# A change to a kernel

A Trainium2 kernel in Tile for eight cores. Each change is traced through the code before it is run; then its result is given, and at the end why.

## The inputs

From the reference program:

~~~python
kernel_name = 'mk_xattn_ffn_d1_seqx_r4_8b3185'
~~~

The reference program's inputs, by name, type and shape, before any split over the cores:

~~~text
x: bfloat16 [4, 512, 512]
ctx_512: bfloat16 [4, 512, 128]
L0_xattn_q_norm_w: bfloat16 [512]
L0_xattn_k_norm_w: bfloat16 [128]
L0_xattn_w_out: bfloat16 [512, 512]
L0_ffn_w_router: bfloat16 [512, 128]
L0_ffn_w_gate: bfloat16 [512, 2048]
L0_ffn_w_up: bfloat16 [512, 2048]
L0_ffn_w_down: bfloat16 [256, 512]
L0_ffn_amplitudes: bfloat16 [128, 8, 2]
L0_ffn_expert_scale: bfloat16 [128]
L0_ffn_shared_w_gate: bfloat16 [512, 512]
L0_ffn_shared_w_up: bfloat16 [512, 512]
L0_ffn_shared_w_down: bfloat16 [512, 512]
~~~

## The kernel

This version passes the check below.

~~~python
from contextlib import ExitStack
import ml_dtypes
import numpy as np
import concourse.bass as bass
from concourse import mybir
from concourse.libnrt import PhysicalAddress, logical_to_physical_core_id
from concourse.replica_groups import get_dma_mask_from_physical
BF = mybir.dt.bfloat16
F32 = mybir.dt.float32
ALU = mybir.AluOpType
ACT = mybir.ActivationFunctionType
P = 128
GROUP = [list(range(8))]
E = mybir.EngineType
BOUND2 = 75.0**2
ARRIVAL = (0, 2, 1, 3)
def input_shard_spec():
    return {
        "x": (("core_a", "core_b"), None, None),
        "ctx_512": (("core_a", "core_b"), None, None),
    }
def _tables():
    inv = 1.0 / 10000.0 ** (np.arange(0, 32, 2, dtype=np.float32) / 32.0)
    f = np.outer(np.arange(512, dtype=np.float32), inv)
    cos = np.concatenate([np.cos(f), np.cos(f)], -1)
    sin = np.concatenate([-np.sin(f), np.sin(f)], -1)
    q = np.zeros((2, P, 257), np.float32)
    i = np.arange(64)
    for h in range(2):
        for j in range(2):
            t = 2 * (128 * j + np.arange(P)) + h
            q[h, :, j * 64 : j * 64 + 32] = cos[t]
            q[h, :, j * 64 + 32 : j * 64 + 64] = sin[t]
        q[h, :, 256] = 2 * np.arange(P) + h
        q[h, :, 128:192] = np.where(2 * i[None, :] + h >= np.arange(P)[:, None], 0.0, -1e30)
    k = np.zeros((P, 256 + 128), np.float32)
    for kt in range(4):
        t = 128 * kt + np.arange(P)
        k[:, kt * 64 : kt * 64 + 32] = cos[t]
        k[:, kt * 64 + 32 : kt * 64 + 64] = sin[t]
    k[:, 256:] = np.eye(P)
    return q.astype(ml_dtypes.bfloat16), k.astype(ml_dtypes.bfloat16)
def kernel(tc, ins, outs):
    nc = tc.nc
    V, S, G, T, SP = nc.vector, nc.scalar, nc.gpsimd, nc.tensor, nc.sync
    out = outs[0]
    qt_np, kt_np = _tables()
    qtab = nc.inline_tensor(qt_np, name="qtab")
    ktab = nc.inline_tensor(kt_np, name="ktab")
    itab = nc.inline_tensor(np.tile(np.arange(256, dtype=np.float32), (P, 1)).astype(ml_dtypes.bfloat16), name="itab")
    pid = SP.partition_id()
    par = pid & 1
    with (
        tc.tile_pool(name="const", bufs=1) as cst,
        tc.tile_pool(name="w", bufs=1) as wp,
        tc.tile_pool(name="work", bufs=2) as wk,
        tc.tile_pool(name="ps", bufs=2, space=bass.MemoryType.PSUM) as pp,
    ):
        ctx = cst.tile([P, 4, P], BF, name="ctx")
        S.dma_start(out=ctx[:], in_=ins["ctx_512"][0].rearrange("(k p) c -> p k c", p=P))
        wkn = cst.tile([P, P], BF, name="wkn")
        S.dma_start(out=wkn[:], in_=ins["L0_xattn_k_norm_w"][:].unsqueeze(0).to_broadcast([P, P]))
        kc = cst.tile([P, 384], BF, name="kc")
        S.dma_start(out=kc[:], in_=ktab[:, :])
        wq = cst.tile([P, 512], BF, name="wq")
        S.dma_start(out=wq[:], in_=ins["L0_xattn_q_norm_w"][:].unsqueeze(0).to_broadcast([P, 512]))
        x = cst.tile([P, 2, 512], BF, name="x")
        xv = ins["x"][0].rearrange("(j p two) c -> two p j c", two=2, p=P)
        for j in range(2):
            SP.dma_start(out=x[:, j], in_=xv[bass.ds(par, 1)].squeeze(0)[:, j])
        qc = cst.tile([P, 257], BF, name="qc")
        SP.dma_start(out=qc[:], in_=qtab[bass.ds(par, 1)].squeeze(0))
        wr = wp.tile([P, 4, P], BF, name="wr")
        SP.dma_start(out=wr[:], in_=ins["L0_ffn_w_router"].rearrange("(a p) c -> p a c", p=P))
        wo = wp.tile([P, 4, 512], BF, name="wo")
        SP.dma_start(out=wo[:], in_=ins["L0_xattn_w_out"].rearrange("(a p) c -> p a c", p=P))
        amp = cst.tile([P, 16], BF, name="amp")
        G.dma_start(out=amp[:], in_=ins["L0_ffn_amplitudes"].rearrange("e k t -> e (k t)"))
        esc = cst.tile([P, 1], BF, name="esc")
        G.dma_start(out=esc[:], in_=ins["L0_ffn_expert_scale"][:].unsqueeze(1))
        def wload(name, lo, hi, tname):
            t = wp.tile([P, 4, hi - lo], BF, name=tname)
            SP.dma_start(out=t[:], in_=ins[name].rearrange("(a p) c -> p a c", p=P)[:, :, lo:hi])
            return t
        sg = wload("L0_ffn_shared_w_gate", 0, 512, "sg")
        su = wload("L0_ffn_shared_w_up", 0, 512, "su")
        wg, wu = [], []
        for f in range(4):
            wg.append(wload("L0_ffn_w_gate", f * 512, f * 512 + 512, f"wg{f}"))
            wu.append(wload("L0_ffn_w_up", f * 512, f * 512 + 512, f"wu{f}"))
        sd = wp.tile([P, 4, 512], BF, name="sd")
        SP.dma_start(out=sd[:], in_=ins["L0_ffn_shared_w_down"].rearrange("(a p) c -> p a c", p=P))
        wd = wp.tile([P, 2, 512], BF, name="wd")
        SP.dma_start(out=wd[:], in_=ins["L0_ffn_w_down"].rearrange("(a p) c -> p a c", p=P))
        iot = cst.tile([P, 256], BF, name="iot")
        SP.dma_start(out=iot[:], in_=itab[:, :])
        ident = kc[:, 256:384]
        nhalf = cst.tile([P, 4], F32, name="nhalf")
        V.memset(nhalf[:], -0.5)
        va = cst.tile([P, 4, 4, 33], BF, name="va")
        V.memset(va[:, :, :, 32:33], 1.0)
        warm = cst.tile([P, 512], BF, name="warm")
        V.memset(warm[:], 0.0)
        ph = [cst.tile([P, 2, 4, P], BF, name=f"ph{i}") for i in range(2)]
        for t in ph:
            V.memset(t[:], 0.0)
        kss = cst.tile([P, 4], F32, name="kss")
        junk = wk.tile([P, 512], BF, name="junk")
        rk = cst.tile([P, 4], F32, name="rk")
        kw = wk.tile([P, 4, 4, 32], BF, name="kw")
        kr = cst.tile([P, 4, P], BF, name="kr")
        kT = cst.tile([P, 512], BF, name="kT")
        kcos = kc[:, 0:256].rearrange("p (k s d) -> p k s d", k=4, s=2)
        kn2 = cst.tile([P, 4], F32, name="kn2")
        junk2 = wk.tile([P, 512], BF, name="junk2")
        def rope(src, dst, cos, sin, tag, eng=V):
            a, b = src.shape[1], src.shape[2]
            t1 = wk.tile([P, a, b, 32], BF, name=f"r1{tag}")
            t2 = wk.tile([P, a, b, 32], BF, name=f"r2{tag}")
            V.tensor_tensor(t1[:], src[:], cos.unsqueeze(2).to_broadcast([P, a, b, 32]), ALU.mult)
            yield
            eng.tensor_tensor(t2[:, :, :, 0:16], src[:, :, :, 16:32], sin[:, :, 0:16].unsqueeze(2).to_broadcast([P, a, b, 16]), ALU.mult)
            eng.tensor_tensor(t2[:, :, :, 16:32], src[:, :, :, 0:16], sin[:, :, 16:32].unsqueeze(2).to_broadcast([P, a, b, 16]), ALU.mult)
            yield
            if a == 1:
                t1v, t2v = (t[:].rearrange("p a (g n) d -> p (a g) n d", g=4) for t in (t1, t2))
            else:
                t1v, t2v = t1[:], t2[:]
            V.tensor_tensor(dst, t1v, t2v, ALU.add)
        def key_rope():
            V.tensor_tensor(kw[:].rearrange("p a b c -> p a (b c)"), ctx[:], wkn[:].unsqueeze(1).to_broadcast([P, 4, P]), ALU.mult)
            for kt in range(4):
                S.activation(junk[:, kt * P : kt * P + P], ctx[:, kt, :], ACT.Square, scale=P**-0.5, accum_out=kss[:, kt : kt + 1])
            ropes = rope(kw, kr[:].rearrange("p a (b c) -> p a b c", b=4), kcos[:, :, 0, :], kcos[:, :, 1, :], "k", G)
            next(ropes)
            next(ropes)
            for kt in range(4):
                S.activation(junk2[:, 0:P], kw[:, kt].rearrange("p b c -> p (b c)"), ACT.Square, accum_out=kn2[:, kt : kt + 1])
            yield
            for _ in ropes:
                pass
            kps = pp.tile([P, 512], BF, name="kps", tag="f", bufs=4)
            for kt in range(4):
                T.transpose(kps[:, kt * P : kt * P + P], kr[:, kt, :], ident)
            S.copy(kT[:], kps[:])
            yield
        def key_scale():
            V.tensor_scalar(kss[:], kss[:], 1e-5, 32.0, ALU.add, ALU.mult)
            G.tensor_tensor(rk[:], kss[:], nhalf[:], ALU.pow)
        qT = [cst.tile([P, 4, P], BF, name=f"qT{j}") for j in range(2)]
        def query(j):
            st = wk.tile([P, 6], F32, name="st")
            mv = wk.tile([P, 2], F32, name="mv")
            V.bn_stats(st[:], x[:, j, :])
            V.bn_aggr(mv[:], st[:])
            rq = wk.tile([P, 1], F32, name="rq")
            vv = wk.tile([P, 1], F32, name="vv")
            V.tensor_scalar(vv[:], mv[:, 1:2], 1.0 + 1e-5, 1e-10, ALU.mult, ALU.add)
            G.tensor_tensor(rq[:], vv[:], nhalf[:, 0:1], ALU.pow)
            yield
            qw = wk.tile([P, 1, 16, 32], BF, name="qw")
            V.scalar_tensor_tensor(qw[:].rearrange("p a b c -> p (a b c)"), x[:, j, :], mv[:, 0:1], wq[:], ALU.subtract, ALU.mult)
            qr = wk.tile([P, 4, 4, 32], BF, name="qr")
            qtb = qc[:, j * 64 : j * 64 + 64].rearrange("p (a s d) -> p a s d", a=1, s=2)
            ropes = rope(qw, qr[:].rearrange("p n g d -> p g n d"), qtb[:, :, 0, :], qtb[:, :, 1, :], "q")
            next(ropes)
            next(ropes)
            dg = wk.tile([P, P], BF, name="dg")
            V.tensor_scalar(dg[:], ident, rq[:], None, ALU.mult)
            for _ in ropes:
                pass
            yield
            qps = pp.tile([P, 512], F32, name="qps", tag="f", bufs=4)
            for n in range(4):
                T.matmul(qps[:, n * P : n * P + P], lhsT=qr[:, n].rearrange("p g d -> p (g d)"), rhs=dg[:], start=True, stop=True)
            yield
            (S.copy if j == 0 else V.tensor_copy)(qT[j][:].rearrange("p a b -> p (a b)"), qps[:])
            yield
        def gram(j):
            for n in range(4):
                T.matmul(gps_[:, j, :], lhsT=qT[j][:, n, :], rhs=qT[j][:, n, :], start=(n == 0), stop=(n == 3))
        mask = qc[:, 128:256]
        def fill(n):
            wps = pp.tile([P, 512], F32, name="wps", tag="f", bufs=4)
            for _ in range(n):
                T.matmul(wps[:], lhsT=warm[:, 0:P], rhs=warm[:], start=True, stop=True)
        def causal(j, kt, filler=True):
            sp = sps.tile([P, 2, 512], F32, name="sp", tag="s")
            w = 64 if kt == 2 * j + 1 else 128
            if kt >= 2 * j:
                for gi in range(2):
                    T.matmul(sp[:, gi, 0 : 4 * w], lhsT=ident, rhs=mask[:, 0:w].unsqueeze(1).to_broadcast([P, 4, w]), start=True, stop=False)
            elif filler:
                T.matmul(sp[:, 0, :], lhsT=warm[:, 0:P], rhs=warm[:], start=True, stop=True)
            return sp
        def products(j, kt, gp, sp=None, filler=True):
            w = 64 if kt == 2 * j + 1 else 128
            sp = sp or causal(j, kt, filler)
            for gi in range(2):
                g = 2 * gp + gi
                r = slice(32 * g, 32 * g + 32)
                T.matmul(
                    sp[:, gi, 0 : 4 * w],
                    lhsT=kT[r, kt * P : kt * P + P],
                    rhs=qT[j][r, :, P - w : P],
                    start=kt < 2 * j,
                    stop=True,
                )
            return sp
        def exps(j, kt, gp, sp):
            half = kt == 2 * j + 1
            w = 64 if half else 128
            pt = ph[gp] if half else wk.tile([P, 2, 4, P], BF, name="pt", bufs=4)
            S.activation(
                pt[:, :, :, P - w : P],
                sp[:, :, 0 : 4 * w].rearrange("p a (n q) -> p a n q", n=4),
                ACT.Exp,
                scale=rk[:, kt : kt + 1],
            )
            return pt
        def scores(j, kt, gp, sp=None, filler=True):
            return exps(j, kt, gp, products(j, kt, gp, sp, filler))
        def av_tiles():
            return [pp.tile([P, 8, 33], F32, name="av", tag="f", bufs=4) for _ in range(2)]
        def values(j, kt, gp, pt, av):
            for gi in range(2):
                for n in range(4):
                    T.matmul(
                        av[gp][:, gi * 4 + n, :],
                        lhsT=pt[:, gi, n, :],
                        rhs=va[:, kt, 2 * gp + gi, :],
                        start=(kt == 0 and gi == 0 and n == 0),
                        stop=(kt == 2 * j + 1 and gi == 1 and n == 3),
                        skip_group_check=True,
                    )
        def normalised(gp, av, ao):
            rec = wk.tile([P, 8], F32, name="rec")
            V.reciprocal(rec[:], av[gp][:, :, 32])
            V.tensor_tensor(
                ao[:, gp * 256 : gp * 256 + 256].rearrange("p (h d) -> p h d", h=8),
                av[gp][:, :, 0:32],
                rec[:].unsqueeze(2).to_broadcast([P, 8, 32]),
                ALU.mult,
            )
        def transposed(src, nblk, name, eng=None):
            tp = pp.tile([P, 512], BF, name="tp", tag="f", bufs=4)
            for b in range(nblk):
                T.transpose(tp[:, b * P : b * P + P], src[:, b * P : b * P + P], ident)
            dst = wk.tile([P, nblk, P], BF, name=name)
            (eng or S.copy)(dst[:].rearrange("p a b -> p (a b)"), tp[:, 0 : nblk * P])
            return dst
        def w_out_transposed(dst, cts=range(4)):
            for c in cts[::2]:
                wps = pp.tile([P, 2, 512], BF, name="wps", tag="f", bufs=4)
                for i in range(2):
                    for a in range(4):
                        T.transpose(wps[:, i, a * P : a * P + P], wo[:, a, (c + i) * P : (c + i) * P + P], ident)
                yield
                V.tensor_copy(dst[:, c : c + 2, :], wps[:])
        woT = wp.tile([P, 4, 512], BF, name="woT")
        def careful_attention():
            krs = wk.tile([P, 4, P], BF, name="krs", bufs=1)
            V.tensor_tensor(krs[:], kr[:], rk[:].unsqueeze(2).to_broadcast([P, 4, P]), ALU.mult)
            ksT = wk.tile([P, 512], BF, name="ksT", bufs=1)
            kp = pp.tile([P, 512], BF, name="kp", tag="f", bufs=4)
            for kt in range(4):
                T.transpose(kp[:, kt * P : kt * P + P], krs[:, kt, :], ident)
            S.copy(ksT[:], kp[:])
            tq = wk.tile([P, 1], F32, name="tq", bufs=1)
            V.tensor_copy(tq[:], qc[:, 256:257])
            pen = wk.tile([P, 256], F32, name="pen", bufs=1)
            V.tensor_scalar(pen[:], iot[:], tq[:], -1e30, ALU.is_gt, ALU.mult)
            aos = cst.tile([P, 2, 512], BF, name="aos")
            woS = wk.tile([P, 4, 512], BF, name="woS", bufs=1)
            for _ in w_out_transposed(woS):
                pass
            with tc.For_i(0, 4, 1, hint_engines=()) as n:
                for j in range(2):
                    L = 256 * j + 256
                    qn = wk.tile([P, P], BF, name="qn")
                    V.tensor_copy(qn[:], qT[j][:, bass.ds(n, 1), :].rearrange("p a q -> p (a q)"))
                    for g in range(4):
                        r = slice(32 * g, 32 * g + 32)
                        sp = pp.tile([P, 512], F32, name="ssp", tag="f", bufs=4)
                        T.matmul(sp[:, 0:L], lhsT=qn[r, :], rhs=ksT[r, 0:L], start=True, stop=True)
                        V.tensor_tensor(sp[:, L - 256 : L], sp[:, L - 256 : L], pen[:], ALU.add)
                        nm = wk.tile([P, 1], F32, name="snm")
                        V.tensor_reduce(nm[:], sp[:, 0:L], mybir.AxisListType.X, ALU.max, negate=True)
                        pr = wk.tile([P, 512], BF, name="spr")
                        dn = wk.tile([P, 1], F32, name="sdn")
                        S.activation(pr[:, 0:L], sp[:, 0:L], ACT.Exp, bias=nm[:], accum_out=dn[:])
                        V.reciprocal(dn[:], dn[:])
                        pT = transposed(pr, L // P, "spT")
                        op = pp.tile([P, 32], F32, name="sop", tag="f", bufs=4)
                        for kt in range(L // P):
                            T.matmul(op[:], lhsT=pT[:, kt, :], rhs=ctx[:, kt, g * 32 : g * 32 + 32], start=(kt == 0), stop=(kt == L // P - 1))
                        V.tensor_scalar(aos[:, j, bass.ds(n * 32 + g * 128, 32)], op[:], dn[:], None, ALU.mult)
            for j in range(2):
                aT = transposed(aos[:, j], 4, "aT")
                yp = pp.tile([P, 512], F32, name="syp", tag="f", bufs=4)
                for ct in range(4):
                    T.matmul(yp[:], lhsT=aT[:, ct, :], rhs=woS[:, ct, :], start=(ct == 0), stop=(ct == 3))
                V.tensor_tensor(x[:, j, :], yp[:], x[:, j, :], ALU.add)
                V.memset(qT[j][:], 0.0)
            V.memset(va[:, :, :, 0:32], 0.0)
            V.memset(ao0[:], 0.0)
            for t in pts:
                V.memset(t[:], 1.0)
            V.memset(s20[:], 0.0)
        def outproj_in(ao, eng):
            return transposed(ao, 4, "aT", eng)
        def residual(j):
            yp = pp.tile([P, 512], F32, name="yp", tag="f", bufs=4)
            T.matmul(yp[:], lhsT=ident, rhs=x[:, j, :], start=True, stop=False)
            return yp
        def outproj(yp, aT):
            for ct in range(4):
                T.matmul(yp[:], lhsT=aT[:, ct, :], rhs=woT[:, ct, :], start=False, stop=(ct == 3))
            st = wk.tile([P, 6], F32, name="st")
            mv = wk.tile([P, 2], F32, name="mv")
            V.bn_stats(st[:], yp[:])
            V.bn_aggr(mv[:], st[:])
            vv = wk.tile([P, 1], F32, name="vv")
            rs = wk.tile([P, 1], F32, name="rs")
            V.tensor_scalar(vv[:], mv[:, 1:2], 1e-5, None, ALU.add)
            G.tensor_tensor(rs[:], vv[:], nhalf[:, 0:1], ALU.pow)
            return yp, mv, rs
        def normed(yp, mv, rs):
            xn = wk.tile([P, 512], BF, name="xn2")
            V.tensor_scalar(xn[:], yp[:], mv[:, 0:1], rs[:], ALU.subtract, ALU.mult)
            return xn
        def mm4(ps, xT, w, c=slice(0, 512)):
            for ct in range(4):
                T.matmul(ps, lhsT=xT[:, ct, :], rhs=w[:, ct, c], start=(ct == 0), stop=(ct == 3))
        def router_logits(xT, exp=True):
            lp = pp.tile([P, P], F32, name="lp", tag="f", bufs=4)
            mm4(lp[:], xT, wr, slice(0, P))
            t8 = wk.tile([P, 8], F32, name="t8")
            V.max(t8[:], lp[:])
            nm = wk.tile([P, 1], F32, name="nm")
            V.tensor_scalar(nm[:], t8[:, 0:1], -1.0, None, ALU.mult)
            ee = wk.tile([P, P], F32, name="ee")
            zz = wk.tile([P, 1], F32, name="zz")
            if exp:
                S.activation(ee[:], lp[:], ACT.Exp, bias=nm[:], accum_out=zz[:])
            else:
                V.tensor_scalar(nm[:], nm[:], 0.5, None, ALU.mult)
                th = wk.tile([P, P], F32, name="th")
                S.activation(th[:], lp[:], ACT.Tanh, bias=nm[:], scale=0.5)
                dn = wk.tile([P, P], F32, name="dn")
                V.tensor_scalar(dn[:], th[:], -1.0, 1.0, ALU.mult, ALU.add)
                V.reciprocal(dn[:], dn[:])
                V.scalar_tensor_tensor(ee[:], th[:], 1.0, dn[:], ALU.add, ALU.mult, accum_out=zz[:])
            return lp, t8, ee, zz
        def router_top(lp, t8, ee, zz):
            em = wk.tile([P, P], BF, name="em")
            s4 = wk.tile([P, 1], F32, name="s4")
            V.scalar_tensor_tensor(em[:], lp[:], t8[:, 3:4], ee[:], ALU.is_ge, ALU.mult, accum_out=s4[:])
            V.scalar_tensor_tensor(zz[:], zz[:], 1e-8, s4[:], ALU.mult, ALU.add)
            V.reciprocal(zz[:], zz[:])
            return em, zz
        def router_mix(em, zz):
            emT = transposed(em, 1, "emT")
            cp = pp.tile([P, 8], F32, name="cp", tag="f", bufs=4)
            T.matmul(cp[:], lhsT=emT[:, 0, :], rhs=mix[:], start=True, stop=True)
            cc = wk.tile([P, 8], F32, name="cc")
            V.tensor_scalar(cc[:], cp[:], zz[:], None, ALU.mult)
            return cc
        class Ffn:
            def __init__(self, yp, xT):
                self.yp, self.xT, self.acc = yp, xT, None
            def gate(self, w):
                g = gps.tile([P, 512], F32, name="g", tag="g")
                mm4(g[:], self.xT, w)
                self.sl = wk.tile([P, 512], BF, name="sl")
                S.activation(self.sl[:], g[:], ACT.Silu)
            def shared_up(self):
                u = gps.tile([P, 512], F32, name="u", tag="g")
                mm4(u[:], self.xT, su)
                self.sh = wk.tile([P, 512], BF, name="sh")
                V.tensor_tensor(self.sh[:], u[:], self.sl[:], ALU.mult)
            def up(self, f, split=False):
                u = gps.tile([P, 512], F32, name="u", tag="g")
                us = [u, u]
                if split:
                    us[1] = gps.tile([P, 512], F32, name="u", tag="g")
                else:
                    mm4(u[:], self.xT, wu[f])
                pr = wk.tile([P, 512], BF, name="pr", bufs=3)
                for kk in range(2):
                    c = slice(kk * 256, kk * 256 + 256)
                    if split:
                        mm4(us[kk][:, c], self.xT, wu[f], c)
                    V.scalar_tensor_tensor(pr[:, c], us[kk][:, c], self.cc[:, 2 * f + kk : 2 * f + kk + 1], self.sl[:, c], ALU.mult, ALU.mult)
                if f in (0, 3):
                    self.acc, self.prev = pr, self.acc
                else:
                    na = wk.tile([P, 512], BF, name="acc")
                    V.tensor_tensor(na[:], self.acc[:], pr[:], ALU.add)
                    self.acc = na
            def shared_in(self):
                self.shT = transposed(self.sh, 4, "shT")
            def shared_down(self):
                for b in range(4):
                    T.matmul(self.yp[:], lhsT=self.shT[:, b, :], rhs=sd[:, b, :], start=False, stop=False, skip_group_check=True)
            def mix_in(self, src, first, last):
                if first:
                    self.mp = pp.tile([P, 2, P], F32, name="mp", tag="f", bufs=4)
                for kk in range(2):
                    for b in range(2):
                        o = kk * 256 + b * P
                        T.matmul(self.mp[:, b, :], lhsT=src[:, o : o + P], rhs=ident, start=(first and kk == 0 and b == 0), stop=(last and kk == 1 and b == 1), skip_group_check=True)
            def down(self):
                mxT = wk.tile([P, 2, P], BF, name="mxT")
                S.copy(mxT[:], self.mp[:])
                for b in range(2):
                    T.matmul(self.yp[:], lhsT=mxT[:, b, :], rhs=wd[:, b, :], start=False, stop=(b == 1), skip_group_check=True)
            def result(self):
                y = [wk.tile([P, 256], BF, name=f"y{i}") for i in range(2)]
                V.tensor_copy(y[0][:], self.yp[:, 0:256])
                S.copy(y[1][:], self.yp[:, 256:512])
                return y
        ov = out.rearrange("b (j p t) c -> j p b t c", j=2, t=2)
        every = [[cst.tile([P, 2, 512], BF, name=f"every{j}{b}") for b in range(4)] for j in range(2)]
        def route(src, dst):
            ps, pd = (logical_to_physical_core_id(c, 0) for c in (src, dst))
            pa = PhysicalAddress.from_phys(pd)
            return pa.pnc, pa.rid, get_dma_mask_from_physical(ps, pd)
        def gather(ys):
            slots = [t for e in every for t in e]
            with tc.collective(replica_groups=GROUP, shared_outs=[t[:] for t in slots], sems=8) as cc:
                for j, y in enumerate(ys):
                    for arm in tc.SwitchCoreId([E.Pool], n=128):
                        me, base = arm.logical, arm.logical - arm.logical % 8
                        if me == base:
                            if j == 0:
                                cc.wait_entry_barrier(synchronizes=[t[:] for t in slots])
                            for b in ARRIVAL:
                                total = sum(2 * route(base + r, base)[2].bit_count() for r in (2 * b, 2 * b + 1) if r)
                                cc.wait_inc(cc.sems[4 * j + b], total, acquire=[every[j][b][:]])
                        else:
                            tid, rid, mask = route(me, base)
                            b, h = divmod(me - base, 2)
                            for i in range(2):
                                cc.remote_dma(
                                    every[j][b][:, h, i * 256 : i * 256 + 256],
                                    y[i][:],
                                    remote_sem=cc.sems[4 * j + b],
                                    pid=tid,
                                    routing_id=rid,
                                    dma_engine_mask=mask,
                                )
                    with tc.If(pid == 0):
                        for i in range(2):
                            SP.dma_start(out=ov[j, :, 0, 0, i * 256 : i * 256 + 256], in_=y[i][:])
                        SP.dma_start(out=ov[j, :, 0, 1], in_=every[j][0][:, 1])
                        for b in ARRIVAL[1:]:
                            SP.dma_start(out=ov[j, :, b], in_=every[j][b][:])
        pools = ExitStack()
        sps = pools.enter_context(tc.tile_pool(name="sps", bufs=2, space=bass.MemoryType.PSUM))
        with tc.manual_schedule(engines={E.PE, E.Activation, E.DVE}):
            fill(11)
            ks, q0, q1 = key_rope(), query(0), query(1)
            next(ks)
            next(q0)
            key_scale()
            next(ks)
            G.tensor_copy(va[:, :, :, 0:32], ctx[:].rearrange("p k (g d) -> p k g d", g=4))
            sp = [causal(0, 0) for gp in range(2)]
            fill(3)
            next(q0)
            next(q0)
            w0, w2 = w_out_transposed(woT, (0, 1)), w_out_transposed(woT, (2, 3))
            next(w0)
            next(q0)
            next(q1)
            p00 = [scores(0, 0, gp, sp[gp]) for gp in range(2)]
            gps_ = pp.tile([P, 2, P], F32, name="gram", tag="f", bufs=4)
            gram(0)
            fill(1)
            av0 = av_tiles()
            p01 = [scores(0, 1, 0)]
            values(0, 0, 0, p00[0], av0)
            next(q1)
            for _ in w0:
                pass
            next(q1)
            p01.append(scores(0, 1, 1))
            values(0, 0, 1, p00[1], av0)
            next(q1)
            rk2 = cst.tile([P, 4], F32, name="rk2")
            V.tensor_tensor(rk2[:], rk[:], rk[:], ALU.mult)
            V.tensor_tensor(rk2[:], rk2[:], kn2[:], ALU.mult)
            mx2 = cst.tile([P, 2], BF, name="mx2")
            V.tensor_reduce(mx2[:, 1:2], rk2[:], mybir.AxisListType.X, ALU.max)
            q10 = scores(1, 0, 0)
            gram(1)
            V.tensor_reduce(mx2[:, 0:1], gps_[:].rearrange("p a b -> p (a b)"), mybir.AxisListType.X, ALU.max)
            values(0, 1, 0, p01[0], av0)
            bps = pp.tile([1, 2, P], F32, name="bps", tag="f", bufs=4)
            for i in range(2):
                T.matmul(bps[:, i, :], lhsT=mx2[:, i : i + 1], rhs=ident, start=True, stop=True)
            values(0, 1, 1, p01[1], av0)
            q11 = scores(1, 0, 1)
            ao0 = cst.tile([P, 512], BF, name="ao0")
            ao1 = cst.tile([P, 512], BF, name="ao1")
            bmx = cst.tile([1, 2], F32, name="bmx")
            V.tensor_reduce(bmx[:], bps[:], mybir.AxisListType.X, ALU.max)
            safe = cst.tile([1, 1], mybir.dt.int32, name="safe")
            V.tensor_scalar(safe[:], bmx[:, 0:1], bmx[:, 1:2], BOUND2, ALU.mult, ALU.is_le)
            normalised(0, av0, ao0)
            normalised(1, av0, ao0)
            next(w2)
            s20 = products(1, 1, 0)
            pts = [q10, q11]
            for _ in w2:
                pass
            ok = nc.values_load(safe[0:1, 0:1], min_val=0, max_val=1)
            with tc.If(ok == 0, preferred_fallthrough_block=False):
                careful_attention()
            q20 = exps(1, 1, 0, s20)
            aT0 = transposed(ao0, 4, "aT", V.tensor_copy)
            s21 = products(1, 1, 1, filler=False)
            q21 = exps(1, 1, 1, s21)
            yp0 = residual(0)
            av1 = av_tiles()
            values(1, 0, 0, q10, av1)
            values(1, 0, 1, q11, av1)
            a2 = cst.tile([P, 16], F32, name="a2")
            G.tensor_tensor(a2[:], amp[:], amp[:], ALU.mult)
            pk = cst.tile([P, 8], F32, name="pk")
            a2v = a2[:].rearrange("p (k t) -> p k t", t=2)
            V.tensor_tensor(pk[:], a2v[:, :, 0], a2v[:, :, 1], ALU.add)
            psum_ = cst.tile([P, 1], F32, name="psum_")
            V.tensor_reduce(psum_[:], pk[:], mybir.AxisListType.X, ALU.add)
            V.tensor_scalar(psum_[:], psum_[:], 1e-8, None, ALU.add)
            V.reciprocal(psum_[:], psum_[:])
            escf = cst.tile([P, 1], F32, name="escf")
            V.tensor_copy(escf[:], esc[:])
            mix = cst.tile([P, 8], BF, name="mix")
            V.tensor_scalar(mix[:], pk[:], psum_[:], escf[:], ALU.mult, ALU.mult)
            n0 = outproj(yp0, aT0)
            q30 = scores(1, 2, 0)
            values(1, 1, 0, q20, av1)
            q31 = scores(1, 2, 1)
            values(1, 1, 1, q21, av1)
            xn0 = normed(*n0)
            q40 = scores(1, 3, 0)
            values(1, 2, 0, q30, av1)
            xT0 = transposed(xn0, 4, "xT", V.tensor_copy)
            q41 = scores(1, 3, 1)
            pools.close()
            gps = pools.enter_context(tc.tile_pool(name="gps", bufs=4, space=bass.MemoryType.PSUM))
            values(1, 2, 1, q31, av1)
            r0 = router_logits(xT0)
            values(1, 3, 0, q40, av1)
            normalised(0, av1, ao1)
            e0 = router_top(*r0)
            f0 = Ffn(yp0, xT0)
            f0.gate(sg)
            values(1, 3, 1, q41, av1)
            normalised(1, av1, ao1)
            f0.shared_up()
            yp1 = residual(1)
            f0.gate(wg[0])
            f0.cc = router_mix(*e0)
            f0.up(0)
            aT1 = transposed(ao1, 4, "aT")
            f0.gate(wg[1])
            n1 = outproj(yp1, aT1)
            f0.up(1)
            f0.shared_in()
            f0.gate(wg[2])
            xn1 = normed(*n1)
            f0.up(2)
            f0.shared_down()
            xT1 = transposed(xn1, 4, "xT")
            f0.gate(wg[3])
            r1 = router_logits(xT1, exp=False)
            f0.up(3)
            e1 = router_top(*r1)
            f1 = Ffn(yp1, xT1)
            f1.gate(sg)
            f0.mix_in(f0.prev, True, False)
            f1.shared_up()
            f1.cc = router_mix(*e1)
            f0.mix_in(f0.acc, False, True)
            f1.gate(wg[0])
            f0.down()
            f1.up(0)
            y0 = f0.result()
            f1.gate(wg[1])
            f1.shared_in()
            f1.up(1)
            f1.shared_down()
            f1.gate(wg[2])
            f1.up(2)
            f1.gate(wg[3])
            f1.up(3, split=True)
            f1.mix_in(f1.prev, True, False)
            f1.mix_in(f1.acc, False, True)
            f1.down()
            y1 = f1.result()
        gather([y0, y1])
        pools.close()
~~~

## The check

Each version is built for the chip and then run in the instruction-level simulator with its race detector on. The run must end, and the outputs must be finite and agree with the reference within bounds. A version can fail by a data race, a semaphore race, a deadlock, NaN or inf, wrong values, a read of memory that it has not written, or a refusal by the build. The simulator fills memory that was never written with NaN and refuses most reads of bytes that still belong to an earlier tile. Tile gives a tile its slot at its first write; tiles of one tag take their slots in the order in which the code first writes them, while other ready work may be reordered; a deadlock over slots is found when the kernel is built.

## Change 1, to the kernel above

~~~diff
--- before.py
+++ after.py
@@ -24,7 +24,7 @@
     f = np.outer(np.arange(512, dtype=np.float32), inv)
     cos = np.concatenate([np.cos(f), np.cos(f)], -1)
     sin = np.concatenate([-np.sin(f), np.sin(f)], -1)
-    q = np.zeros((2, P, 257), np.float32)
+    q = np.zeros((2, P, 321), np.float32)
     i = np.arange(64)
     for h in range(2):
         for j in range(2):
@@ -32,6 +32,7 @@
             q[h, :, j * 64 : j * 64 + 32] = cos[t]
             q[h, :, j * 64 + 32 : j * 64 + 64] = sin[t]
         q[h, :, 256] = 2 * np.arange(P) + h
+        q[h, :, 257:321] = 2 * i[None, :] + h >= np.arange(P)[:, None]
         q[h, :, 128:192] = np.where(2 * i[None, :] + h >= np.arange(P)[:, None], 0.0, -1e30)
     k = np.zeros((P, 256 + 128), np.float32)
     for kt in range(4):
@@ -68,7 +69,7 @@
         xv = ins["x"][0].rearrange("(j p two) c -> two p j c", two=2, p=P)
         for j in range(2):
             SP.dma_start(out=x[:, j], in_=xv[bass.ds(par, 1)].squeeze(0)[:, j])
-        qc = cst.tile([P, 257], BF, name="qc")
+        qc = cst.tile([P, 321], BF, name="qc")
         SP.dma_start(out=qc[:], in_=qtab[bass.ds(par, 1)].squeeze(0))
         wr = wp.tile([P, 4, P], BF, name="wr")
         SP.dma_start(out=wr[:], in_=ins["L0_ffn_w_router"].rearrange("(a p) c -> p a c", p=P))
@@ -102,8 +103,9 @@
         warm = cst.tile([P, 512], BF, name="warm")
         V.memset(warm[:], 0.0)
         ph = [cst.tile([P, 2, 4, P], BF, name=f"ph{i}") for i in range(2)]
-        for t in ph:
-            V.memset(t[:], 0.0)
+        phv = [t[:].rearrange("p a n q -> p (a n) q") for t in ph]
+        for t in phv:
+            V.memset(t[:, :, 0:64], 0.0)
         kss = cst.tile([P, 4], F32, name="kss")
         junk = wk.tile([P, 512], BF, name="junk")
         rk = cst.tile([P, 4], F32, name="rk")
@@ -160,6 +162,7 @@
             yield
             qw = wk.tile([P, 1, 16, 32], BF, name="qw")
             V.scalar_tensor_tensor(qw[:].rearrange("p a b c -> p (a b c)"), x[:, j, :], mv[:, 0:1], wq[:], ALU.subtract, ALU.mult)
+            yield
             qr = wk.tile([P, 4, 4, 32], BF, name="qr")
             qtb = qc[:, j * 64 : j * 64 + 64].rearrange("p (a s d) -> p a s d", a=1, s=2)
             ropes = rope(qw, qr[:].rearrange("p n g d -> p g n d"), qtb[:, :, 0, :], qtb[:, :, 1, :], "q")
@@ -178,59 +181,60 @@
             yield
         def gram(j):
             for n in range(4):
-                T.matmul(gps_[:, j, :], lhsT=qT[j][:, n, :], rhs=qT[j][:, n, :], start=(n == 0), stop=(n == 3))
+                T.matmul(gram_ps[:, j, :], lhsT=qT[j][:, n, :], rhs=qT[j][:, n, :], start=(n == 0), stop=(n == 3))
         mask = qc[:, 128:256]
         def fill(n):
             wps = pp.tile([P, 512], F32, name="wps", tag="f", bufs=4)
             for _ in range(n):
                 T.matmul(wps[:], lhsT=warm[:, 0:P], rhs=warm[:], start=True, stop=True)
-        def causal(j, kt, filler=True):
+        def causal():
             sp = sps.tile([P, 2, 512], F32, name="sp", tag="s")
-            w = 64 if kt == 2 * j + 1 else 128
-            if kt >= 2 * j:
+            for gi in range(2):
+                T.matmul(sp[:, gi, :], lhsT=ident, rhs=mask.unsqueeze(1).to_broadcast([P, 4, P]), start=True, stop=False)
+            return sp
+        def products(j, kt, gp, sp=None):
+            first = sp is None
+            if first:
+                sp = sps.tile([P, 2, 512], F32, name="sp", tag="s")
+            for gi in range(2):
+                r = slice(64 * gp + 32 * gi, 64 * gp + 32 * gi + 32)
+                T.matmul(sp[:, gi, :], lhsT=kT[r, kt * P : kt * P + P], rhs=qT[j][r, :, :], start=first, stop=True)
+            return sp
+        def half_products(j, gp, preset):
+            kt = 2 * j + 1
+            sp = sps.tile([P, 2, 512], F32, name="sp", tag="s")
+            if preset:
                 for gi in range(2):
-                    T.matmul(sp[:, gi, 0 : 4 * w], lhsT=ident, rhs=mask[:, 0:w].unsqueeze(1).to_broadcast([P, 4, w]), start=True, stop=False)
-            elif filler:
-                T.matmul(sp[:, 0, :], lhsT=warm[:, 0:P], rhs=warm[:], start=True, stop=True)
+                    T.matmul(sp[:, gi, 0:256], lhsT=ident, rhs=mask[:, 0:64].unsqueeze(1).to_broadcast([P, 4, 64]), start=True, stop=False)
+            for gi in range(2):
+                r = slice(64 * gp + 32 * gi, 64 * gp + 32 * gi + 32)
+                T.matmul(sp[:, gi, 0:256], lhsT=kT[r, kt * P : kt * P + P], rhs=qT[j][r, :, 64:P], start=not preset, stop=True)
             return sp
-        def products(j, kt, gp, sp=None, filler=True):
-            w = 64 if kt == 2 * j + 1 else 128
-            sp = sp or causal(j, kt, filler)
-            for gi in range(2):
-                g = 2 * gp + gi
-                r = slice(32 * g, 32 * g + 32)
-                T.matmul(
-                    sp[:, gi, 0 : 4 * w],
-                    lhsT=kT[r, kt * P : kt * P + P],
-                    rhs=qT[j][r, :, P - w : P],
-                    start=kt < 2 * j,
-                    stop=True,
-                )
-            return sp
-        def exps(j, kt, gp, sp):
-            half = kt == 2 * j + 1
-            w = 64 if half else 128
-            pt = ph[gp] if half else wk.tile([P, 2, 4, P], BF, name="pt", bufs=4)
+        def exps(kt, sp):
+            pt = wk.tile([P, 2, 4, P], BF, name="pt", bufs=6)
+            S.activation(pt[:].rearrange("p a n q -> p (a n q)"), sp[:].rearrange("p a c -> p (a c)"), ACT.Exp, scale=rk[:, kt : kt + 1])
+            return pt
+        def half_exps(j, gp, sp):
             S.activation(
-                pt[:, :, :, P - w : P],
-                sp[:, :, 0 : 4 * w].rearrange("p a (n q) -> p a n q", n=4),
+                ph[gp][:, :, :, 64:P],
+                sp[:, :, 0:256].rearrange("p a (n q) -> p a n q", n=4),
                 ACT.Exp,
-                scale=rk[:, kt : kt + 1],
+                scale=rk[:, 2 * j + 1 : 2 * j + 2],
             )
-            return pt
-        def scores(j, kt, gp, sp=None, filler=True):
-            return exps(j, kt, gp, products(j, kt, gp, sp, filler))
+        def hide(pv):
+            V.tensor_tensor(pv, pv, qc[:, 257:321].unsqueeze(1).to_broadcast([P, pv.shape[1], 64]), ALU.mult)
         def av_tiles():
             return [pp.tile([P, 8, 33], F32, name="av", tag="f", bufs=4) for _ in range(2)]
         def values(j, kt, gp, pt, av):
+            half = kt == 2 * j + 1
             for gi in range(2):
                 for n in range(4):
                     T.matmul(
                         av[gp][:, gi * 4 + n, :],
-                        lhsT=pt[:, gi, n, :],
+                        lhsT=ph[gp][:, gi, n, :] if half else pt[:, gi, n, :],
                         rhs=va[:, kt, 2 * gp + gi, :],
                         start=(kt == 0 and gi == 0 and n == 0),
-                        stop=(kt == 2 * j + 1 and gi == 1 and n == 3),
+                        stop=(half and gi == 1 and n == 3),
                         skip_group_check=True,
                     )
         def normalised(gp, av, ao):
@@ -274,6 +278,8 @@
             woS = wk.tile([P, 4, 512], BF, name="woS", bufs=1)
             for _ in w_out_transposed(woS):
                 pass
+            bank = pp.tile([P, 512], F32, name="bank", tag="f", bufs=4)
+            tp, op = bank[:].bitcast(BF), bank[:, 256:288]
             with tc.For_i(0, 4, 1, hint_engines=()) as n:
                 for j in range(2):
                     L = 256 * j + 256
@@ -281,20 +287,21 @@
                     V.tensor_copy(qn[:], qT[j][:, bass.ds(n, 1), :].rearrange("p a q -> p (a q)"))
                     for g in range(4):
                         r = slice(32 * g, 32 * g + 32)
-                        sp = pp.tile([P, 512], F32, name="ssp", tag="f", bufs=4)
-                        T.matmul(sp[:, 0:L], lhsT=qn[r, :], rhs=ksT[r, 0:L], start=True, stop=True)
-                        V.tensor_tensor(sp[:, L - 256 : L], sp[:, L - 256 : L], pen[:], ALU.add)
+                        T.matmul(bank[:, 0:L], lhsT=qn[r, :], rhs=ksT[r, 0:L], start=True, stop=True)
+                        V.tensor_tensor(bank[:, L - 256 : L], bank[:, L - 256 : L], pen[:], ALU.add)
                         nm = wk.tile([P, 1], F32, name="snm")
-                        V.tensor_reduce(nm[:], sp[:, 0:L], mybir.AxisListType.X, ALU.max, negate=True)
+                        V.tensor_reduce(nm[:], bank[:, 0:L], mybir.AxisListType.X, ALU.max, negate=True)
                         pr = wk.tile([P, 512], BF, name="spr")
                         dn = wk.tile([P, 1], F32, name="sdn")
-                        S.activation(pr[:, 0:L], sp[:, 0:L], ACT.Exp, bias=nm[:], accum_out=dn[:])
+                        S.activation(pr[:, 0:L], bank[:, 0:L], ACT.Exp, bias=nm[:], accum_out=dn[:])
                         V.reciprocal(dn[:], dn[:])
-                        pT = transposed(pr, L // P, "spT")
-                        op = pp.tile([P, 32], F32, name="sop", tag="f", bufs=4)
+                        pT = wk.tile([P, 4, P], BF, name="spT")
                         for kt in range(L // P):
-                            T.matmul(op[:], lhsT=pT[:, kt, :], rhs=ctx[:, kt, g * 32 : g * 32 + 32], start=(kt == 0), stop=(kt == L // P - 1))
-                        V.tensor_scalar(aos[:, j, bass.ds(n * 32 + g * 128, 32)], op[:], dn[:], None, ALU.mult)
+                            T.transpose(tp[:, kt * P : kt * P + P], pr[:, kt * P : kt * P + P], ident)
+                        S.copy(pT[:, 0 : L // P, :].rearrange("p a b -> p (a b)"), tp[:, 0:L])
+                        for kt in range(L // P):
+                            T.matmul(op, lhsT=pT[:, kt, :], rhs=ctx[:, kt, g * 32 : g * 32 + 32], start=(kt == 0), stop=(kt == L // P - 1))
+                        V.tensor_scalar(aos[:, j, bass.ds(n * 32 + g * 128, 32)], op, dn[:], None, ALU.mult)
             for j in range(2):
                 aT = transposed(aos[:, j], 4, "aT")
                 yp = pp.tile([P, 512], F32, name="syp", tag="f", bufs=4)
@@ -302,13 +309,15 @@
                     T.matmul(yp[:], lhsT=aT[:, ct, :], rhs=woS[:, ct, :], start=(ct == 0), stop=(ct == 3))
                 V.tensor_tensor(x[:, j, :], yp[:], x[:, j, :], ALU.add)
                 V.memset(qT[j][:], 0.0)
+            V.tensor_copy(yp0[:], x[:, 0, :])
+            stats(yp0, st0)
             V.memset(va[:, :, :, 0:32], 0.0)
-            V.memset(ao0[:], 0.0)
+            for t in av1:
+                V.memset(t[:], 0.0)
             for t in pts:
                 V.memset(t[:], 1.0)
-            V.memset(s20[:], 0.0)
-        def outproj_in(ao, eng):
-            return transposed(ao, 4, "aT", eng)
+            for t in sp1:
+                V.memset(t[:], 0.0)
         def residual(j):
             yp = pp.tile([P, 512], F32, name="yp", tag="f", bufs=4)
             T.matmul(yp[:], lhsT=ident, rhs=x[:, j, :], start=True, stop=False)
@@ -316,16 +325,16 @@
         def outproj(yp, aT):
             for ct in range(4):
                 T.matmul(yp[:], lhsT=aT[:, ct, :], rhs=woT[:, ct, :], start=False, stop=(ct == 3))
-            st = wk.tile([P, 6], F32, name="st")
-            mv = wk.tile([P, 2], F32, name="mv")
+        def stat_tiles():
+            return [wk.tile([P, n], F32, name=f"ln{n}{i}") for i, n in enumerate((6, 2, 1, 1))]
+        def stats(yp, tiles):
+            st, mv, vv, rs = tiles
             V.bn_stats(st[:], yp[:])
             V.bn_aggr(mv[:], st[:])
-            vv = wk.tile([P, 1], F32, name="vv")
-            rs = wk.tile([P, 1], F32, name="rs")
             V.tensor_scalar(vv[:], mv[:, 1:2], 1e-5, None, ALU.add)
             G.tensor_tensor(rs[:], vv[:], nhalf[:, 0:1], ALU.pow)
-            return yp, mv, rs
-        def normed(yp, mv, rs):
+        def normed(yp, tiles):
+            _, mv, _, rs = tiles
             xn = wk.tile([P, 512], BF, name="xn2")
             V.tensor_scalar(xn[:], yp[:], mv[:, 0:1], rs[:], ALU.subtract, ALU.mult)
             return xn
@@ -464,68 +473,85 @@
             next(ks)
             next(q0)
             key_scale()
+            next(q0)
             next(ks)
             G.tensor_copy(va[:, :, :, 0:32], ctx[:].rearrange("p k (g d) -> p k g d", g=4))
-            sp = [causal(0, 0) for gp in range(2)]
-            fill(3)
+            sp = [causal() for gp in range(2)]
+            fill(2)
             next(q0)
             next(q0)
             w0, w2 = w_out_transposed(woT, (0, 1)), w_out_transposed(woT, (2, 3))
             next(w0)
             next(q0)
             next(q1)
-            p00 = [scores(0, 0, gp, sp[gp]) for gp in range(2)]
-            gps_ = pp.tile([P, 2, P], F32, name="gram", tag="f", bufs=4)
+            next(q1)
+            next(q1)
+            p00 = [exps(0, products(0, 0, gp, sp[gp])) for gp in range(2)]
+            gram_ps = pp.tile([P, 2, P], F32, name="gram", tag="f", bufs=4)
             gram(0)
-            fill(1)
-            av0 = av_tiles()
-            p01 = [scores(0, 1, 0)]
-            values(0, 0, 0, p00[0], av0)
+            fill(2)
+            for gp in range(2):
+                half_exps(0, gp, half_products(0, gp, True))
             next(q1)
             for _ in w0:
                 pass
             next(q1)
-            p01.append(scores(0, 1, 1))
-            values(0, 0, 1, p00[1], av0)
-            next(q1)
+            av0 = av_tiles()
+            for gp in range(2):
+                values(0, 0, gp, p00[gp], av0)
+            q10 = exps(0, products(1, 0, 0))
+            gram(1)
+            next(w2)
             rk2 = cst.tile([P, 4], F32, name="rk2")
             V.tensor_tensor(rk2[:], rk[:], rk[:], ALU.mult)
             V.tensor_tensor(rk2[:], rk2[:], kn2[:], ALU.mult)
             mx2 = cst.tile([P, 2], BF, name="mx2")
             V.tensor_reduce(mx2[:, 1:2], rk2[:], mybir.AxisListType.X, ALU.max)
-            q10 = scores(1, 0, 0)
-            gram(1)
-            V.tensor_reduce(mx2[:, 0:1], gps_[:].rearrange("p a b -> p (a b)"), mybir.AxisListType.X, ALU.max)
-            values(0, 1, 0, p01[0], av0)
+            V.tensor_reduce(mx2[:, 0:1], gram_ps[:].rearrange("p a b -> p (a b)"), mybir.AxisListType.X, ALU.max)
+            for gp in range(2):
+                values(0, 1, gp, None, av0)
+            q11 = exps(0, products(1, 0, 1))
+            ao0 = cst.tile([P, 512], BF, name="ao0")
+            ao1 = cst.tile([P, 512], BF, name="ao1")
+            normalised(0, av0, ao0)
+            normalised(1, av0, ao0)
+            for _ in w2:
+                pass
             bps = pp.tile([1, 2, P], F32, name="bps", tag="f", bufs=4)
             for i in range(2):
                 T.matmul(bps[:, i, :], lhsT=mx2[:, i : i + 1], rhs=ident, start=True, stop=True)
-            values(0, 1, 1, p01[1], av0)
-            q11 = scores(1, 0, 1)
-            ao0 = cst.tile([P, 512], BF, name="ao0")
-            ao1 = cst.tile([P, 512], BF, name="ao1")
+            fill(1)
+            aT0 = transposed(ao0, 4, "aT", V.tensor_copy)
+            q20 = exps(1, products(1, 1, 0))
             bmx = cst.tile([1, 2], F32, name="bmx")
             V.tensor_reduce(bmx[:], bps[:], mybir.AxisListType.X, ALU.max)
             safe = cst.tile([1, 1], mybir.dt.int32, name="safe")
             V.tensor_scalar(safe[:], bmx[:, 0:1], bmx[:, 1:2], BOUND2, ALU.mult, ALU.is_le)
-            normalised(0, av0, ao0)
-            normalised(1, av0, ao0)
-            next(w2)
-            s20 = products(1, 1, 0)
-            pts = [q10, q11]
-            for _ in w2:
-                pass
+            yp0 = residual(0)
+            outproj(yp0, aT0)
+            q21 = exps(1, products(1, 1, 1))
+            av1 = av_tiles()
+            values(1, 0, 0, q10, av1)
+            values(1, 0, 1, q11, av1)
+            st0 = stat_tiles()
+            stats(yp0, st0)
+            q30 = exps(2, products(1, 2, 0))
+            s31 = products(1, 2, 1)
+            pts = [q20, q21, q30]
+            sp1 = [s31]
             ok = nc.values_load(safe[0:1, 0:1], min_val=0, max_val=1)
             with tc.If(ok == 0, preferred_fallthrough_block=False):
                 careful_attention()
-            q20 = exps(1, 1, 0, s20)
-            aT0 = transposed(ao0, 4, "aT", V.tensor_copy)
-            s21 = products(1, 1, 1, filler=False)
-            q21 = exps(1, 1, 1, s21)
-            yp0 = residual(0)
-            av1 = av_tiles()
-            values(1, 0, 0, q10, av1)
-            values(1, 0, 1, q11, av1)
+            q31 = exps(2, s31)
+            values(1, 1, 0, q20, av1)
+            xn0 = normed(yp0, st0)
+            hide(q30[:].rearrange("p a n q -> p (a n) q")[:, :, 0:64])
+            values(1, 1, 1, q21, av1)
+            half_exps(1, 0, half_products(1, 0, False))
+            xT0 = transposed(xn0, 4, "xT", V.tensor_copy)
+            values(1, 2, 0, q30, av1)
+            half_exps(1, 1, half_products(1, 1, False))
+            hide(q31[:].rearrange("p a n q -> p (a n) q")[:, :, 0:64])
             a2 = cst.tile([P, 16], F32, name="a2")
             G.tensor_tensor(a2[:], amp[:], amp[:], ALU.mult)
             pk = cst.tile([P, 8], F32, name="pk")
@@ -539,26 +565,18 @@
             V.tensor_copy(escf[:], esc[:])
             mix = cst.tile([P, 8], BF, name="mix")
             V.tensor_scalar(mix[:], pk[:], psum_[:], escf[:], ALU.mult, ALU.mult)
-            n0 = outproj(yp0, aT0)
-            q30 = scores(1, 2, 0)
-            values(1, 1, 0, q20, av1)
-            q31 = scores(1, 2, 1)
-            values(1, 1, 1, q21, av1)
-            xn0 = normed(*n0)
-            q40 = scores(1, 3, 0)
-            values(1, 2, 0, q30, av1)
-            xT0 = transposed(xn0, 4, "xT", V.tensor_copy)
-            q41 = scores(1, 3, 1)
+            r0 = router_logits(xT0)
+            for t in phv:
+                hide(t[:, :, 64:P])
             pools.close()
             gps = pools.enter_context(tc.tile_pool(name="gps", bufs=4, space=bass.MemoryType.PSUM))
             values(1, 2, 1, q31, av1)
-            r0 = router_logits(xT0)
-            values(1, 3, 0, q40, av1)
+            f0 = Ffn(yp0, xT0)
+            f0.gate(sg)
+            values(1, 3, 0, None, av1)
             normalised(0, av1, ao1)
             e0 = router_top(*r0)
-            f0 = Ffn(yp0, xT0)
-            f0.gate(sg)
-            values(1, 3, 1, q41, av1)
+            values(1, 3, 1, None, av1)
             normalised(1, av1, ao1)
             f0.shared_up()
             yp1 = residual(1)
@@ -567,11 +585,13 @@
             f0.up(0)
             aT1 = transposed(ao1, 4, "aT")
             f0.gate(wg[1])
-            n1 = outproj(yp1, aT1)
+            outproj(yp1, aT1)
+            st1 = stat_tiles()
+            stats(yp1, st1)
             f0.up(1)
             f0.shared_in()
             f0.gate(wg[2])
-            xn1 = normed(*n1)
+            xn1 = normed(yp1, st1)
             f0.up(2)
             f0.shared_down()
             xT1 = transposed(xn1, 4, "xT")
~~~

### Trace

1. The hunks in order.
- `_tables`: `q` widens from 257 to 321 columns; 257:321 holds a 0/1 mask. `qc` becomes [P, 321].
- `ph`: only columns 0:64 are zeroed, through the views `phv`.
- `query`: one more `yield`, after `qw`.
- `gram` writes `gram_ps`, a new name.
- `causal`, `products`, `half_products`, `exps`, `half_exps`, `hide` are rewritten; tag "s" (2 slots of 2 banks), `pt` bufs 4 to 6.
- `values` reads `ph[gp]` for half tiles.
- `careful_attention`: one `bank` tile, allocated before the loop, with aliases `tp`, `op`; new fix-up writes to `yp0`, `st0`, `av1`, `sp1`.
- `outproj` is split into `outproj`, `stat_tiles`, `stats`.
- The main schedule is reordered; the `If` moves to after `s31`.

2. Generator counts. `query` now yields after the `pow`, after `qw`, after the rope, after the matmuls, after the copy: five. For `q0`: `next` before `key_scale` (1), after it (2), two after `fill(2)` (3, 4), one after `next(w0)` (5). `qT[0]` is written before `products(0, 0, ...)`. For `q1`: three consecutive, then one, then one after `w0`: five, so `qT[1]` is written before `products(1, 0, 0)`. `key_rope` yields twice and has two `next` calls. All closed.

3. Work-pool sharing in `query`. `st`, `mv`, `rq`, `vv`, `qw`, `qr` have two bufs; q0 and q1 take one each. `outproj` formerly used `st`; the new tags are `ln60`, `ln21`, `ln12`, `ln13`, distinct by `{n}{i}`. `st0` and `st1` take one slot each. `normed` reads `mv`, `rs` from the same list. Order `st, mv, vv, rs` matches widths 6, 2, 1, 1. Sound.

4. Tag "s" order, two slots of [P,2,512] F32 (4 KiB, two banks). Writes: sp0, sp1 (causal); `half_products(0,0)`, `(0,1)`; products(1,0,0); (1,0,1); (1,1,0); (1,1,1); (1,2,0); s31; then half (1,0), (1,1). Each third writer waits for the first tile's `exps`. `p00` is a comprehension issuing both exps before the halves. Is any writer issued before the earlier reader, in PE program order? At s31 the two holders are (1,1,1) and (1,2,0); q21's exp precedes, so the slot frees. At half (1,0) the holder needed is (1,2,0), whose exp `q30` precedes the `If`. No cycle. PSUM total: pp "f" 4 banks, sps 4 banks, 8 in all.

5. Tag "f", 4 slots, in order of first write: fill wps; kps; fill(2) wps; qps0; w0's wps; qps1; gram; fill(2); w0's second `next` finishes its copy; av0 x2; w2's wps; bps; fill; tp(aT0); yp0; av1 x2; ...
The q0 steps: qps0 is written at q0's 4th `next`, before `next(w0)`, and copied at the 5th. `next(q1)` thrice: qw, the rope; is the third past the rope? Yields 1, 2, 3: the third ends before the matmuls. So gram is first written before qps1. Live at gram: w0 wps (not yet copied), gram. Then fill(2): the fourth back is qps0, copied. Live sequence: ..., fill, qps0, w0, gram, fill, qps1, av0a, av0b, w2, bps, fill, tp, yp0, av1a, av1b.
Slots freed: qps1 displaces qps0 (or whichever is free); live then: w0 (copied on DVE after `next(q1)` #4, before #5). av0a needs a slot: live w0 (copied), gram (live until the mx2 reduce, with gram(1) pending), fill (done), qps1 (copied at #5). av0a, av0b take two of them. w2 then: live gram, av0a, av0b, plus one free. Four live. `gram_ps` is reduced after `next(w2)`; the reduce depends on gram(1), already issued on PE before `next(w2)`. bps is written after `for _ in w2` copies, av0 is normalised and gram is reduced. Fine even with strict rotation: w2 takes w0/qps1's place, bps takes gram's place or another freed one.
Then fill, tp, yp0: freed. yp0, av1a, av1b live, plus one slot at the `If`. yp0 precedes av1 here: `residual(0)` after bps; bps is read by the bmx reduce, issued before.

6. At the `If`: held "f": yp0, av1a, av1b, and one more slot. Previous holders: fill, tp (copied). So one slot is free. `careful_attention` first uses `kp` (copied to ksT), then `w_out_transposed(woS)` twice (each copied), then `bank`, then after the loop `tp`, `syp` per j. Within one slot these are sequential: kp, wps, wps, bank, then `transposed` tp, copied, then yp, read, repeat. Does syp release wait on nothing later? `transposed` copies before `yp` is written. bank is last read by `V.tensor_scalar(aos...)` in the loop, before. One slot suffices; strict rotation is the reason for the single `bank`. But would Tile take any freed slot? Free pool: yes.

7. `bank` aliasing. `tp = bank[:].bitcast(BF)` is [P,1024] bf16; the transposes write columns 0:512, bytes 0:1024; `op` is F32 columns 256:288, bytes 1024:1152. Scores occupy up to 2 KiB; exp to `pr` reads them first, and Tile tracks same-bank pairs within a tensor. Transposes overwrite scores after exp reads them; `op` overwrites columns 256:288 after exp. The transpose clears the bank's bits, and `start=True` on op's first matmul clears again; nothing accumulates across. Trip 0, j=0: L=256, tp writes 256 bf16 = 512 bytes. j=1: L=512, 1024 bytes, ending exactly where `op` begins. Transposes write BF into an F32 tile's bitcast; input dtype is BF, so dtype matches. Unit step, even runs. Legal. Next g: at j=1 the score matmul overwrites `op` after the `aos` read, tracked. `start` group flags on one tile: each group closes with `stop`.

8. `pT` is [P,4,P] with `pT[:, 0 : L // P, :]` flattened, contiguous. tp[:,0:L] matches. Closed.

9. Fix-up writes in the `If`. `stats(yp0, st0)` after `V.tensor_copy(yp0[:], x[:,0,:])`: x has been updated with attention. The copy into `yp0` is an output to F32 PSUM: 4-byte. Later `shared_down` uses start=False onto yp0; bits: yp0's matmuls set every column in that bank and nothing has cleared that bank since, so accumulation adds to the copied data. Good. yp1 = residual(1) then reads x[:,1], and ao1 must be zero: av1 zeroed.
Denominator: `av1` memset 0 covers column 32; remaining contributions come from kt=1, 2, 3. va's data columns are zero, ones column 32 remains 1. pts q20, q21, q30 set to 1; s31 zeroed gives exp 1. half tiles: qT zero gives exp(0)=1, with scale rk finite, hidden by a mask. So the denominator is positive and the numerator 0. But q10/q11's prior contributions in av1 are zeroed. Finite.

10. Does memset on av1 interact with bits? Subsequent values are start=False (kt != 0): bits set per column by the first group. `start` on gi==0,n==0 at kt 0 clears the bank and the other columns overwrite and set. Adds onto 0. Good. s31 memset: no later matmul.

11. Masking without presets for j=1. `products(1,2,gp)` adds no mask; exp of hidden scores is bounded by BOUND2 (|score| up to 75, e^75 about 3.7e32, finite in bf16). `hide` multiplies columns 0:64 of the diagonal tile by the 0/1 mask: kt=2 against queries 0:64, i.e. token 2i+h >= p; queries 64:128 cover tokens 128+ and need no mask. The old mask tile had 128:192 patterned and 192:256 zero: equal. half tile kt=3 uses queries 64:128: local i matches. `hide(t[:, :, 64:P])` covers it, columns 0:64 zero. Kt=1 for j=1 needs no mask. In the unsafe case the `If` zeroes qT, so no overflow there; but q10..q30 exps run before the `If`. Unsafe scores could give inf there; they are overwritten: q20, q21, q30 by memset, av1 by memset. In the passing code q10 and q11 were also computed before; here q31 uses zeroed s31. In the safe run nothing overflows; q10 was already unmasked before the check.

12. `hide` order. `hide(q30)` comes before `values(1,2,0,q30)`; `hide(q31)` before `values(1,2,1,q31)`; `hide(phv)` before `values(1,3,...)`. ph reuse: `half_exps(1,gp)` after `values(0,1,gp)`. half (0) uses preset mask -1e30, so no hide is needed. rk positive scales -1e30 to a zero exp. Operands BF in SBUF, in place elementwise, same AP: safe.

13. `half_products` for preset: mask[:, 0:64], columns 0:256 = 4 heads x 64; qT[j][r, :, 64:P] is 4x64. Match. `exps` flattens [P,1024] across two banks, ScalarE read; `products` fill all 512 in each bank, all written. The flattening `pt` equals (gi, n, q). Fine.

14. `pt` bufs=6: p00 x2, q10, q11, q20, q21, q30, q31. The seventh (q30) needs p00[0], read; eighth q31 needs p00[1]. Growth is 2 x 2 KiB = 4 KiB. Is SBUF near the limit? Weights: sg, su, sd, wo, woT 4 KiB each = 20; wg, wu 8 x 4 = 32; wr 1; wd 2: 55 KiB; every 8 x 2 = 16 KiB; work tiles around 60 KiB. Far under 208.

15. Names inside closures: `yp0`, `st0`, `av1`, `sp1`, `pts` are assigned before the `If` call. `mask`, `gram_ps` too. `ao0` is already consumed into `aT0`, so dropping its memset is consistent with yp0's overwrite. woT for c 0..3 is complete after w2, before `outproj(yp0, aT0)`.

16. Slots after the `If`: tag "f" tp (xT0), lp, with yp0, av1 x2 live: one slot. `r0` lp is live until `router_top(*r0)`, after `normalised(0)`; between come gate(sg) (gps), values, no "f" tile. yp1 is written after both normalised and router_top. Then cp, tp, shT: av1 freed. emT's `transposed` needs a slot: live yp0, yp1, two free. Fine. `gps` opens after the `sps` close; its first write waits for half exps.

17. Residual risk: manual order on DVE with `hide(phv)` waits for Activation only, after `router_logits`, whose exp follows the half exps. No cycle. Weighing all, the riskiest access is `bank` reuse in the conditional loop and the slot for kp; both close through same-tile tracking and the copied aT0 tile. The forecast is a pass.

Verdict before the run: it passes the check (chance of passing: 77 in 100).

### Result

The version passed the check.

## Why change 1 passed

A near version deadlocked:

~~~text
concourse.bass_interp.DeadlockException: Deadlock detected!
Tile ssp_513 (needed by I-504, BassTileLoopBlock from kernel.py::283) is waiting for a slot of tag 'f' of pool 'ps' (bufs=4); only 3 of that tag's slots are held (by av_420, av_421, yp_409), but this control-flow block can't start until as many are free as its body uses.
If the tiles on a line above must be live at the same time, raise bufs= for their tag or give some of them another tag.
Core 0, ins I-676, InstMatmult from kernel.py::254 deadlocked waiting for instruction I-530, InstTensorScalarPtr from kernel.py::303 to complete in instruction I-676
[cut]
~~~

From that version to this one (the hunks that bear on the fault; 7 others are left out):

~~~diff
--- before.py
+++ after.py
@@ -288,18 +288,19 @@
                     for g in range(4):
                         r = slice(32 * g, 32 * g + 32)
-                        sp = pp.tile([P, 512], F32, name="ssp", tag="f", bufs=4)
-                        T.matmul(sp[:, 0:L], lhsT=qn[r, :], rhs=ksT[r, 0:L], start=True, stop=True)
-                        V.tensor_tensor(sp[:, L - 256 : L], sp[:, L - 256 : L], pen[:], ALU.add)
+                        T.matmul(bank[:, 0:L], lhsT=qn[r, :], rhs=ksT[r, 0:L], start=True, stop=True)
+                        V.tensor_tensor(bank[:, L - 256 : L], bank[:, L - 256 : L], pen[:], ALU.add)
                         nm = wk.tile([P, 1], F32, name="snm")
-                        V.tensor_reduce(nm[:], sp[:, 0:L], mybir.AxisListType.X, ALU.max, negate=True)
+                        V.tensor_reduce(nm[:], bank[:, 0:L], mybir.AxisListType.X, ALU.max, negate=True)
                         pr = wk.tile([P, 512], BF, name="spr")
                         dn = wk.tile([P, 1], F32, name="sdn")
-                        S.activation(pr[:, 0:L], sp[:, 0:L], ACT.Exp, bias=nm[:], accum_out=dn[:])
+                        S.activation(pr[:, 0:L], bank[:, 0:L], ACT.Exp, bias=nm[:], accum_out=dn[:])
                         V.reciprocal(dn[:], dn[:])
-                        pT = transposed(pr, L // P, "spT")
-                        op = pp.tile([P, 32], F32, name="sop", tag="f", bufs=4)
+                        pT = wk.tile([P, 4, P], BF, name="spT")
                         for kt in range(L // P):
-                            T.matmul(op[:], lhsT=pT[:, kt, :], rhs=ctx[:, kt, g * 32 : g * 32 + 32], start=(kt == 0), stop=(kt == L // P - 1))
-                        V.tensor_scalar(aos[:, j, bass.ds(n * 32 + g * 128, 32)], op[:], dn[:], None, ALU.mult)
+                            T.transpose(tp[:, kt * P : kt * P + P], pr[:, kt * P : kt * P + P], ident)
+                        S.copy(pT[:, 0 : L // P, :].rearrange("p a b -> p (a b)"), tp[:, 0:L])
+                        for kt in range(L // P):
+                            T.matmul(op, lhsT=pT[:, kt, :], rhs=ctx[:, kt, g * 32 : g * 32 + 32], start=(kt == 0), stop=(kt == L // P - 1))
+                        V.tensor_scalar(aos[:, j, bass.ds(n * 32 + g * 128, 32)], op, dn[:], None, ALU.mult)
             for j in range(2):
                 aT = transposed(aos[:, j], 4, "aT")
@@ -490,5 +491,6 @@
             gram(0)
             fill(2)
-            half_exps(0, half_products(0, True))
+            for gp in range(2):
+                half_exps(0, gp, half_products(0, gp, True))
             next(q1)
             for _ in w0:
~~~

The place most likely to break is the fallback inside `tc.If(ok == 0, ...)`. At that point `yp0` and the two `av1` tiles hold three of the four slots of tag "f", because `outproj(yp0, aT0)` and `values(1, 0, ...)` now come before the `If` and the tiles are still needed after it.

The near version's message shows what stopped its loop: this control-flow block "can't start until as many are free as its body uses". Its loop body took "f" tiles itself: `ssp`, the `tp` of `transposed(pr, L // P, "spT")`, and `sop`. The message says that three slots were held, by `av_420`, `av_421` and `yp_409`. That leaves one, the body evidently needed more, and none of the three could be released before the block ended.

Here `bank = pp.tile([P, 512], F32, name="bank", tag="f", bufs=4)` stands before `tc.For_i`, and `tp, op = bank[:].bitcast(BF), bank[:, 256:288]` serve the transposes and the output product. The loop body uses one "f" tile, `bank`, so the one free slot is enough for the loop to start; the fallback's "f" tiles outside the loop are each read before the next is written. Sharing is sound: the Exp has read the scores into `pr` before the transposes overwrite them. The transposes fill at most bytes 0 to 1023, and `op` begins at byte 1024.

On a chip. No chip run of this version is shown, and a pass in the simulator leaves that open.

The trace in hindsight. The forecast was right. Step 6 decided it, with step 7: three held slots, one free, and one `bank` for the loop. Step 6's "strict rotation is the reason for the single `bank`" is false: the reason is that the near version's loop, whose body took its own "f" tiles, could not start with one slot free: as the message puts it, it "can't start until as many are free as its body uses". Step 5's first list, which puts qps1 before gram, is false; its own recount, "the third ends before the matmuls", is right and gives the live list "fill, qps0, w0, gram, fill, qps1". By that list the tile four places before the second fill is the first fill, so "the fourth back is qps0" is false, without consequence. Step 5's "Fine even with strict rotation" is false too: in strict rotation the second `av0` tile would take the slot of `gram`, whose reduce waits for `gram(1)`, and `gram(1)` comes after `values(0, 0, gp, p00[gp], av0)` on the TensorEngine. The order works because a tile may take any free slot. Step 11's "In the passing code q10 and q11 were also computed before" holds, as `pts = [q10, q11]` shows. Step 14's work-pool figure, "around 60 KiB", was an estimate. The pass settles the slot doubts of steps 4, 5 and 16, and the SBUF space doubt.

To carry over. When tiles come to stay live across a loop in Tile, count the slots of each tag left free at its entry against the tiles of that tag that its body itself takes; one tile reused by views in place of several keeps that loop from asking for more than one.
